# First raw-semaphore version of the whole DLRM tower: embedding gathers, two CIN layers and the top MLP, pipelined over five engines

A Trainium2 kernel in raw Bass, reviewed for correctness before it was run.

## The reference

~~~python
import numpy as np
import jax
import jax.numpy as jnp
def _softmax(x, axis=-1):
    return jax.nn.softmax(x, axis=axis)
def _gelu(x):
    return jax.nn.gelu(x, approximate=True)
def _silu(x):
    return jax.nn.silu(x)
def _sigmoid(x):
    return jax.nn.sigmoid(x)
def _layernorm(x, axis=-1, eps=1e-05):
    m = jnp.mean(x, axis=axis, keepdims=True)
    v = jnp.var(x, axis=axis, keepdims=True)
    return (x - m) / jnp.sqrt(v + eps)
def _scatter_add(tgt, idx, src, axis=0):
    return tgt.at[idx].add(src)
def _segment_sum(src, seg, n):
    return jax.ops.segment_sum(src, seg, n)
kernel_name = 'mk_dlrm_tower_d1_rec_r8_aa4b4a'
def setup_inputs(seed: int=0):
    np.random.seed(seed)
    _w = jnp.asarray
    def _rec_inputs():
        import jax
        import jax.numpy as jnp
        _tk = jax.random.key(seed)
        dense_ctx = jax.random.normal(jax.random.fold_in(_tk, 190), (1024, 16), jnp.float32)
        ids = jnp.stack([jax.random.randint(jax.random.fold_in(_tk, 200 + f), (1024,), 0, v, jnp.int32) for f, v in enumerate([12500, 1000, 125000, 1250, 125000, 1250, 1000, 1250, 1000, 125000, 125000, 125000, 1000, 12500, 1250, 12500, 125000, 12500, 12500, 12500, 12500, 1000, 12500, 1000, 12500, 1250, 12500, 1000, 1250, 1250, 1250, 1250])], axis=1)
        tbl_0 = 0.05 * jax.random.normal(jax.random.fold_in(_tk, 500 + 0), (12500, 32), jnp.float32)
        tbl_1 = 0.05 * jax.random.normal(jax.random.fold_in(_tk, 500 + 1), (1000, 32), jnp.float32)
        tbl_2 = 0.05 * jax.random.normal(jax.random.fold_in(_tk, 500 + 2), (125000, 32), jnp.float32)
        tbl_3 = 0.05 * jax.random.normal(jax.random.fold_in(_tk, 500 + 3), (1250, 32), jnp.float32)
        tbl_4 = 0.05 * jax.random.normal(jax.random.fold_in(_tk, 500 + 4), (125000, 32), jnp.float32)
        tbl_5 = 0.05 * jax.random.normal(jax.random.fold_in(_tk, 500 + 5), (1250, 32), jnp.float32)
        tbl_6 = 0.05 * jax.random.normal(jax.random.fold_in(_tk, 500 + 6), (1000, 32), jnp.float32)
        tbl_7 = 0.05 * jax.random.normal(jax.random.fold_in(_tk, 500 + 7), (1250, 32), jnp.float32)
        tbl_8 = 0.05 * jax.random.normal(jax.random.fold_in(_tk, 500 + 8), (1000, 32), jnp.float32)
        tbl_9 = 0.05 * jax.random.normal(jax.random.fold_in(_tk, 500 + 9), (125000, 32), jnp.float32)
        tbl_10 = 0.05 * jax.random.normal(jax.random.fold_in(_tk, 500 + 10), (125000, 32), jnp.float32)
        tbl_11 = 0.05 * jax.random.normal(jax.random.fold_in(_tk, 500 + 11), (125000, 32), jnp.float32)
        tbl_12 = 0.05 * jax.random.normal(jax.random.fold_in(_tk, 500 + 12), (1000, 32), jnp.float32)
        tbl_13 = 0.05 * jax.random.normal(jax.random.fold_in(_tk, 500 + 13), (12500, 32), jnp.float32)
        tbl_14 = 0.05 * jax.random.normal(jax.random.fold_in(_tk, 500 + 14), (1250, 32), jnp.float32)
        tbl_15 = 0.05 * jax.random.normal(jax.random.fold_in(_tk, 500 + 15), (12500, 32), jnp.float32)
        tbl_16 = 0.05 * jax.random.normal(jax.random.fold_in(_tk, 500 + 16), (125000, 32), jnp.float32)
        tbl_17 = 0.05 * jax.random.normal(jax.random.fold_in(_tk, 500 + 17), (12500, 32), jnp.float32)
        tbl_18 = 0.05 * jax.random.normal(jax.random.fold_in(_tk, 500 + 18), (12500, 32), jnp.float32)
        tbl_19 = 0.05 * jax.random.normal(jax.random.fold_in(_tk, 500 + 19), (12500, 32), jnp.float32)
        tbl_20 = 0.05 * jax.random.normal(jax.random.fold_in(_tk, 500 + 20), (12500, 32), jnp.float32)
        tbl_21 = 0.05 * jax.random.normal(jax.random.fold_in(_tk, 500 + 21), (1000, 32), jnp.float32)
        tbl_22 = 0.05 * jax.random.normal(jax.random.fold_in(_tk, 500 + 22), (12500, 32), jnp.float32)
        tbl_23 = 0.05 * jax.random.normal(jax.random.fold_in(_tk, 500 + 23), (1000, 32), jnp.float32)
        tbl_24 = 0.05 * jax.random.normal(jax.random.fold_in(_tk, 500 + 24), (12500, 32), jnp.float32)
        tbl_25 = 0.05 * jax.random.normal(jax.random.fold_in(_tk, 500 + 25), (1250, 32), jnp.float32)
        tbl_26 = 0.05 * jax.random.normal(jax.random.fold_in(_tk, 500 + 26), (12500, 32), jnp.float32)
        tbl_27 = 0.05 * jax.random.normal(jax.random.fold_in(_tk, 500 + 27), (1000, 32), jnp.float32)
        tbl_28 = 0.05 * jax.random.normal(jax.random.fold_in(_tk, 500 + 28), (1250, 32), jnp.float32)
        tbl_29 = 0.05 * jax.random.normal(jax.random.fold_in(_tk, 500 + 29), (1250, 32), jnp.float32)
        tbl_30 = 0.05 * jax.random.normal(jax.random.fold_in(_tk, 500 + 30), (1250, 32), jnp.float32)
        tbl_31 = 0.05 * jax.random.normal(jax.random.fold_in(_tk, 500 + 31), (1250, 32), jnp.float32)
        _rk = jax.random.fold_in(_tk, 7)
        W_top1 = 0.0606339 * jax.random.normal(jax.random.fold_in(_tk, 801), (272, 512), jnp.float32)
        W_top2 = 0.0441942 * jax.random.normal(jax.random.fold_in(_tk, 802), (512, 256), jnp.float32)
        W_top3 = 0.0625 * jax.random.normal(jax.random.fold_in(_tk, 803), (256, 1), jnp.float32)
        b_top1 = jnp.zeros((512,), jnp.float32)
        b_top2 = jnp.zeros((256,), jnp.float32)
        return (dense_ctx, ids, tbl_0, tbl_1, tbl_2, tbl_3, tbl_4, tbl_5, tbl_6, tbl_7, tbl_8, tbl_9, tbl_10, tbl_11, tbl_12, tbl_13, tbl_14, tbl_15, tbl_16, tbl_17, tbl_18, tbl_19, tbl_20, tbl_21, tbl_22, tbl_23, tbl_24, tbl_25, tbl_26, tbl_27, tbl_28, tbl_29, tbl_30, tbl_31, W_top1, b_top1, W_top2, b_top2, W_top3)
    dense_ctx, ids, tbl_0, tbl_1, tbl_2, tbl_3, tbl_4, tbl_5, tbl_6, tbl_7, tbl_8, tbl_9, tbl_10, tbl_11, tbl_12, tbl_13, tbl_14, tbl_15, tbl_16, tbl_17, tbl_18, tbl_19, tbl_20, tbl_21, tbl_22, tbl_23, tbl_24, tbl_25, tbl_26, tbl_27, tbl_28, tbl_29, tbl_30, tbl_31, W_top1, b_top1, W_top2, b_top2, W_top3 = _rec_inputs()
    def _L0_rec_setup():
        import jax, jax.numpy as jnp
        import numpy as np
        B, F, D = (512, 32, 32)
        LAYER_SIZE = [128, 128]
        def _cin_forward(inputs, filters):
            x0 = inputs
            prev = inputs
            outs = []
            for W in filters:
                z = jnp.einsum('bhd,bmd->bhmd', x0, prev)
                b, h, m, d = z.shape
                z = z.reshape(b, h * m, d)
                cur = jnp.einsum('bpd,pn->bnd', z, W[0])
                cur = jax.nn.relu(cur)
                prev = cur
                outs.append(cur)
            result = jnp.concatenate(outs, axis=1)
            return jnp.sum(result, axis=-1)
        key = jax.random.key(seed)
        k1, k2, k3 = jax.random.split(key, 3)
        inputs = jax.random.normal(k1, (B, F, D), dtype=jnp.float32)
        field_nums = [F] + LAYER_SIZE
        filter_0 = jax.random.normal(k2, (1, field_nums[0] * field_nums[0], field_nums[1]), dtype=jnp.float32) * 0.05
        filter_1 = jax.random.normal(k3, (1, field_nums[0] * field_nums[1], field_nums[2]), dtype=jnp.float32) * 0.05
        return {'inputs': inputs, 'filter_0': filter_0, 'filter_1': filter_1}
    _L0_rec_all = _L0_rec_setup()
    _L0_rec_in = {k: v for k, v in _L0_rec_all.items() if k in ('filter_0', 'filter_1')}
    del _L0_rec_all
    return {'dense_ctx': dense_ctx, 'ids': ids, 'tbl_0': tbl_0, 'tbl_1': tbl_1, 'tbl_2': tbl_2, 'tbl_3': tbl_3, 'tbl_4': tbl_4, 'tbl_5': tbl_5, 'tbl_6': tbl_6, 'tbl_7': tbl_7, 'tbl_8': tbl_8, 'tbl_9': tbl_9, 'tbl_10': tbl_10, 'tbl_11': tbl_11, 'tbl_12': tbl_12, 'tbl_13': tbl_13, 'tbl_14': tbl_14, 'tbl_15': tbl_15, 'tbl_16': tbl_16, 'tbl_17': tbl_17, 'tbl_18': tbl_18, 'tbl_19': tbl_19, 'tbl_20': tbl_20, 'tbl_21': tbl_21, 'tbl_22': tbl_22, 'tbl_23': tbl_23, 'tbl_24': tbl_24, 'tbl_25': tbl_25, 'tbl_26': tbl_26, 'tbl_27': tbl_27, 'tbl_28': tbl_28, 'tbl_29': tbl_29, 'tbl_30': tbl_30, 'tbl_31': tbl_31, 'W_top1': W_top1, 'b_top1': b_top1, 'W_top2': W_top2, 'b_top2': b_top2, 'W_top3': W_top3, 'L0_rec_filter_0': _L0_rec_in['filter_0'], 'L0_rec_filter_1': _L0_rec_in['filter_1']}
def reference(dense_ctx, ids, tbl_0, tbl_1, tbl_2, tbl_3, tbl_4, tbl_5, tbl_6, tbl_7, tbl_8, tbl_9, tbl_10, tbl_11, tbl_12, tbl_13, tbl_14, tbl_15, tbl_16, tbl_17, tbl_18, tbl_19, tbl_20, tbl_21, tbl_22, tbl_23, tbl_24, tbl_25, tbl_26, tbl_27, tbl_28, tbl_29, tbl_30, tbl_31, W_top1, b_top1, W_top2, b_top2, W_top3, L0_rec_filter_0, L0_rec_filter_1):
    import jax
    import jax.numpy as jnp
    def _L0_rec_ref(inputs, filter_0, filter_1):
        import jax, jax.numpy as jnp
        import numpy as np
        B, F, D = (512, 32, 32)
        LAYER_SIZE = [128, 128]
        def _cin_forward(inputs, filters):
            x0 = inputs
            prev = inputs
            outs = []
            for W in filters:
                z = jnp.einsum('bhd,bmd->bhmd', x0, prev)
                b, h, m, d = z.shape
                z = z.reshape(b, h * m, d)
                cur = jnp.einsum('bpd,pn->bnd', z, W[0])
                cur = jax.nn.relu(cur)
                prev = cur
                outs.append(cur)
            result = jnp.concatenate(outs, axis=1)
            return jnp.sum(result, axis=-1)
        return _cin_forward(inputs, (filter_0, filter_1))
    e = jnp.stack([tbl_0[ids[:, 0]], tbl_1[ids[:, 1]], tbl_2[ids[:, 2]], tbl_3[ids[:, 3]], tbl_4[ids[:, 4]], tbl_5[ids[:, 5]], tbl_6[ids[:, 6]], tbl_7[ids[:, 7]], tbl_8[ids[:, 8]], tbl_9[ids[:, 9]], tbl_10[ids[:, 10]], tbl_11[ids[:, 11]], tbl_12[ids[:, 12]], tbl_13[ids[:, 13]], tbl_14[ids[:, 14]], tbl_15[ids[:, 15]], tbl_16[ids[:, 16]], tbl_17[ids[:, 17]], tbl_18[ids[:, 18]], tbl_19[ids[:, 19]], tbl_20[ids[:, 20]], tbl_21[ids[:, 21]], tbl_22[ids[:, 22]], tbl_23[ids[:, 23]], tbl_24[ids[:, 24]], tbl_25[ids[:, 25]], tbl_26[ids[:, 26]], tbl_27[ids[:, 27]], tbl_28[ids[:, 28]], tbl_29[ids[:, 29]], tbl_30[ids[:, 30]], tbl_31[ids[:, 31]]], axis=1)
    z = _L0_rec_ref(e, L0_rec_filter_0, L0_rec_filter_1)
    z = z.reshape(z.shape[0], -1)
    h = jnp.concatenate([z, dense_ctx], axis=1)
    h = jnp.maximum(h @ W_top1 + b_top1, 0.0)
    h = jnp.maximum(h @ W_top2 + b_top2, 0.0)
    y = h @ W_top3
    return y
_drawn_inputs = setup_inputs
def setup_inputs(seed=0):
    import zlib
    import numpy as np
    out = dict(_drawn_inputs(seed))
    spreads = {'b_top1': (0.0, 0.435), 'b_top2': (0.0, 0.436)}
    factors = {'tbl_0': 5.965,
     'tbl_1': 6.23,
     'tbl_2': 6.149,
     'tbl_3': 6.333,
     'tbl_4': 6.126,
     'tbl_5': 6.085,
     'tbl_6': 5.827,
     'tbl_7': 6.257,
     'tbl_8': 6.092,
     'tbl_9': 5.845,
     'tbl_10': 5.87,
     'tbl_11': 6.112,
     'tbl_12': 6.104,
     'tbl_13': 5.743,
     'tbl_14': 6.287,
     'tbl_15': 6.109,
     'tbl_16': 6.289,
     'tbl_17': 6.354,
     'tbl_18': 6.251,
     'tbl_19': 6.498,
     'tbl_20': 5.757,
     'tbl_21': 5.97,
     'tbl_22': 6.108,
     'tbl_23': 5.99,
     'tbl_24': 5.995,
     'tbl_25': 6.0,
     'tbl_26': 5.956,
     'tbl_27': 6.05,
     'tbl_28': 6.463,
     'tbl_29': 6.352,
     'tbl_30': 5.985,
     'tbl_31': 5.897,
     'L0_rec_filter_1': 8.0}
    for name, (base, spread) in spreads.items():
        noise = np.random.default_rng([zlib.crc32(name.encode()), seed]).standard_normal(out[name].shape)
        drawn = base * np.exp(spread * noise) if base else spread * noise
        out[name] = jnp.asarray(drawn.astype(out[name].dtype))
    for name, factor in factors.items():
        out[name] = (out[name] * factor).astype(out[name].dtype)
    return out
~~~

## The kernel

A first version; none has passed the check yet.

The kernel processes 1024 rows in eight batch tiles and splits the 32 embedding dimensions into quads of four. Quad n is prepared while quad n-1 is mixed and quad n-2 is summed. Layer 1 folds the symmetric pair products into 33-cyclic shifts. Layer 2 uses hi/lo float32r matmuls, whose results ACT and DVE scale and Pool adds up. Pool also spreads the next batch tile's 32 table gathers over the current tile's eight mixing quads, so that they hide behind the arithmetic.

~~~python
from contextlib import ExitStack
from typing import NamedTuple
import numpy as np
import concourse.bass as bass
from concourse import mybir
P = 128
F32 = mybir.dt.float32
F32R = mybir.dt.float32r
I32 = mybir.dt.int32
U32 = mybir.dt.uint32
ALU = mybir.AluOpType
ACT = mybir.ActivationFunctionType
AX = mybir.AxisListType.X
FIELDS = 32
DIM = 32
BATCH = 1024
UNITS = 128
DENSE = 16
HID1, HID2 = 512, 256
BTILES = BATCH // P
QD = 4
QUADS = DIM // QD
ITERS = BTILES * QUADS
CYCLE = FIELDS + 1
LAST_SHIFT = CYCLE // 2
SHIFTS = P // FIELDS
CHUNKS = LAST_SHIFT // SHIFTS + 1
COPIES = 5
ROUNDS = CHUNKS + 1
GROUP = 4
STEPS = QD * FIELDS // GROUP
BANKS = STEPS // 2
TILE_BANKS = BANKS // QD
MACS = BANKS * GROUP
SLOTS = 8
POOL_OPS = 6
MLP_PE, MLP_ACT = 4, 9
class Quad(NamedTuple):
    n: object
    bt: object
    q: object
    prepares: bool
    mixes: bool
    sums: bool
    opens: bool
    closes: bool
def quads(engine):
    yield Quad(0, 0, 0, True, False, False, True, False)
    yield Quad(1, 0, 1, True, True, False, False, False)
    with engine.Fori(2, QUADS) as q:
        yield Quad(q, 0, q, True, True, True, False, False)
    with engine.Fori(1, BTILES) as bt:
        yield Quad(bt * QUADS, bt, 0, True, True, True, True, False)
        yield Quad(bt * QUADS + 1, bt, 1, True, True, True, False, True)
        with engine.Fori(2, QUADS) as q:
            yield Quad(bt * QUADS + q, bt, q, True, True, True, False, False)
    yield Quad(ITERS, BTILES, 0, False, True, True, True, False)
    yield Quad(ITERS + 1, BTILES, 1, False, False, True, False, True)
def wait(engine, semaphore, count):
    if isinstance(count, int) and count <= 0:
        return
    engine.wait_ge(semaphore, count)
def build_program(nc, dense, ids, tables, w1t, b1t, w2t, b2t, w3t, filter0, filter1, out):
    ctx = ExitStack()
    with ctx:
        def sb(name, shape, dt=F32):
            return ctx.enter_context(nc.sbuf_tensor(name, shape, dt))
        def ps(name):
            return ctx.enter_context(nc.psum_tensor(name, [P, 512], F32))
        def sem(name):
            return ctx.enter_context(nc.semaphore(name))
        ids_sb = sb("ids_sb", [P, BTILES, FIELDS], I32)
        idx_now = sb("idx_now", [P, FIELDS], I32)
        e_land = sb("e_land", [P, FIELDS, DIM])
        e_cur = sb("e_cur", [P, DIM, CYCLE])
        run32 = sb("run32", [P, QD, SHIFTS, FIELDS])
        run33 = sb("run33", [P, QD, COPIES, CYCLE])
        x0 = sb("x0", [P, QD, FIELDS])
        ident = sb("ident", [P, P])
        fold_a = sb("fold_a", [P, CHUNKS, UNITS])
        fold_b = sb("fold_b", [P, CHUNKS, UNITS])
        w0 = sb("w0", [P, CHUNKS, UNITS])
        base_t = sb("base_t", [P, 512])
        pairs = sb("pairs", [P, 2, 512])
        cur1 = sb("cur1", [P, 512])
        cur1_hi = sb("cur1_hi", [P, 512], F32R)
        cur1_lo = sb("cur1_lo", [P, 512], F32R)
        w1_raw = sb("w1_raw", [P, FIELDS * UNITS])
        w1_hi = sb("w1_hi", [P, FIELDS * UNITS], F32R)
        w1_lo = sb("w1_lo", [P, FIELDS * UNITS], F32R)
        mac = sb("mac", [P, 2, 2, UNITS])
        prod = sb("prod", [P, SLOTS, GROUP * UNITS])
        sum_a = sb("sum_a", [P, GROUP * UNITS])
        sum_b = sb("sum_b", [P, GROUP * UNITS])
        sum_c = sb("sum_c", [P, 2 * UNITS])
        sum_d = sb("sum_d", [P, 2 * UNITS])
        cur2 = sb("cur2", [P, QD, UNITS])
        acc1 = sb("acc1", [P, QD, P])
        acc2 = sb("acc2", [P, QD, UNITS])
        sum1 = sb("sum1", [P, P])
        sum2 = sb("sum2", [P, UNITS])
        dense_sb = sb("dense_sb", [P, BTILES, DENSE])
        dense_now = sb("dense_now", [P, DENSE])
        in2_t = sb("in2_t", [P, P])
        in3_t = sb("in3_t", [DENSE, P])
        top1 = sb("top1", [P, 2, HID1])
        top1_d = sb("top1_d", [DENSE, HID1])
        top2 = sb("top2", [P, HID1 // P, HID2])
        top3 = sb("top3", [P, HID2 // P])
        bias1 = sb("bias1", [P, HID1 // P])
        bias2 = sb("bias2", [P, HID2 // P])
        h1_t = sb("h1_t", [P, HID1 // P, P])
        h2_t = sb("h2_t", [P, HID2 // P, P])
        y_sb = sb("y_sb", [1, BATCH])
        mix = [ps(f"mix{i}") for i in range(4)]
        trans = [ps(f"trans{i}") for i in range(2)]
        cur1_ps = ps("cur1_ps")
        mlp_ps = ps("mlp_ps")
        ids_loaded = sem("ids_loaded")
        idx_ready = sem("idx_ready")
        gathered = sem("gathered")
        land_copied = sem("land_copied")
        fold_loaded = sem("fold_loaded")
        fold_zeroed = sem("fold_zeroed")
        zero_field = sem("zero_field")
        w0_ready = sem("w0_ready")
        w1_loaded = [sem(f"w1_loaded{i}") for i in range(4)]
        w1_hi_ready = sem("w1_hi_ready")
        w1_lo_ready = sem("w1_lo_ready")
        mlp_loaded = sem("mlp_loaded")
        dense_loaded = sem("dense_loaded")
        ident_steps = sem("ident_steps")
        quad_staged = sem("quad_staged")
        x0_staged = sem("x0_staged")
        transposed = sem("transposed")
        base_ready = sem("base_ready")
        pairs_ready = sem("pairs_ready")
        layer1_done = sem("layer1_done")
        cur1_ready = sem("cur1_ready")
        hi_ready = sem("hi_ready")
        lo_ready = sem("lo_ready")
        mix_done = sem("mix_done")
        macs_done = sem("macs_done")
        prods_done = sem("prods_done")
        pool_done = sem("pool_done")
        acc1_added = sem("acc1_added")
        acc1_closed = sem("acc1_closed")
        acc1_zeroed = sem("acc1_zeroed")
        acc2_added = sem("acc2_added")
        acc2_closed = sem("acc2_closed")
        acc2_zeroed = sem("acc2_zeroed")
        dense_ready = sem("dense_ready")
        mlp_pe = sem("mlp_pe")
        mlp_act = sem("mlp_act")
        stored = sem("stored")
        block = ctx.enter_context(nc.Block())
        w1_view = filter1[0].rearrange("(h m) n -> m h n", m=UNITS)
        w0_view = filter0[0]
        W1_PART = FIELDS * UNITS // 4
        def fold_loads():
            for shift in range(LAST_SHIFT + 1):
                t = shift // SHIFTS
                s = SHIFTS - 1 - shift % SHIFTS if t < CHUNKS - 1 else 0
                for m0, m1, turn in ((0, FIELDS - shift, 0), (CYCLE - shift, FIELDS, CYCLE)):
                    if m0 >= m1:
                        continue
                    a0 = (m0 + shift - turn) * FIELDS + m0
                    b0 = m0 * FIELDS + m0 + shift - turn
                    span = (m1 - m0 - 1) * (FIELDS + 1) + 1
                    rows = slice(FIELDS * s + m0, FIELDS * s + m1)
                    yield fold_a[rows, t, :], w0_view[a0:a0 + span:FIELDS + 1, :]
                    if shift:
                        yield fold_b[rows, t, :], w0_view[b0:b0 + span:FIELDS + 1, :]
        N_FOLD = len(list(fold_loads()))
        @block.sync
        def _(sp):
            sp.dma_start(ids_sb[:], ids.rearrange("(t p) f -> p t f", p=P)).then_inc(ids_loaded, 16)
            sp.wait_ge(fold_zeroed, 2)
            for dst, src in fold_loads():
                sp.dma_start(dst, src).then_inc(fold_loaded, 16)
            sp.dma_start(dense_sb[:], dense.rearrange("(t p) c -> p t c", p=P)).then_inc(dense_loaded, 16)
            sp.dma_start(top1[:], w1t[0:2 * P, :].rearrange("(k p) n -> p k n", p=P)).then_inc(mlp_loaded, 16)
            sp.dma_start(top1_d[:], w1t[2 * P:2 * P + DENSE, :]).then_inc(mlp_loaded, 16)
            sp.dma_start(top2[:], w2t.rearrange("(k p) n -> p k n", p=P)).then_inc(mlp_loaded, 16)
            with nc.allow_non_contiguous_dma(reason="a few hundred words"):
                sp.dma_start(top3[:], w3t.rearrange("(k p) o -> p (k o)", p=P)).then_inc(mlp_loaded, 16)
                sp.dma_start(bias1[:], b1t.rearrange("(k p) -> p k", p=P)).then_inc(mlp_loaded, 16)
                sp.dma_start(bias2[:], b2t.rearrange("(k p) -> p k", p=P)).then_inc(mlp_loaded, 16)
            sp.wait_ge(mlp_act, MLP_ACT * BTILES)
            sp.dma_start(out.rearrange("b o -> o b"), y_sb[:]).then_inc(stored, 16)
            sp.wait_ge(stored, 16)
        @block.gpsimd
        def _(pool):
            def set_indices(bt):
                nc.gpsimd.tensor_copy(idx_now[:], ids_sb[:, bt, :]).then_inc(idx_ready, 1)
                pool.wait_ge(idx_ready, bt + 1)
            def gather(f):
                nc.gpsimd.indirect_dma_start(
                    out=e_land[:, f, :], out_offset=None, in_=tables[f],
                    in_offset=bass.IndirectOffsetOnAxis(ap=idx_now[:, f:f + 1].bitcast(U32), axis=0),
                ).then_inc(gathered, 16)
            pool.wait_ge(ids_loaded, 16)
            set_indices(0)
            for f in range(FIELDS):
                gather(f)
            nc.gpsimd.memset(ident[:], 0.0).then_inc(ident_steps, 1)
            pool.wait_ge(ident_steps, 1)
            nc.gpsimd.affine_select(out=ident[:], in_=ident[:], compare_op=ALU.not_equal, fill=1.0,
                                    base=0, pattern=[[-1, P]], channel_multiplier=1).then_inc(ident_steps, 1)
            def add_products(quad, j):
                tile = (quad.n - 1) * QD + j
                ops = tile * POOL_OPS
                slot = [(j * TILE_BANKS + i) % SLOTS for i in range(TILE_BANKS)]
                wait(pool, pool_done, ops - POOL_OPS + 3)
                pool.wait_ge(prods_done, tile * 16 + 2 * GROUP)
                nc.gpsimd.tensor_tensor(sum_a[:], prod[:, slot[0], :], prod[:, slot[1], :],
                                        ALU.add).then_inc(pool_done, 1)
                pool.wait_ge(prods_done, tile * 16 + 4 * GROUP)
                nc.gpsimd.tensor_tensor(sum_b[:], prod[:, slot[2], :], prod[:, slot[3], :],
                                        ALU.add).then_inc(pool_done, 1)
                pool.wait_ge(pool_done, ops + 2)
                nc.gpsimd.tensor_tensor(sum_a[:], sum_a[:], sum_b[:], ALU.add).then_inc(pool_done, 1)
                pool.wait_ge(pool_done, ops + 3)
                nc.gpsimd.tensor_tensor(sum_c[:], sum_a[:, 0:2 * UNITS], sum_a[:, 2 * UNITS:],
                                        ALU.add).then_inc(pool_done, 1)
                pool.wait_ge(pool_done, ops + 4)
                pool.wait_ge(macs_done, (tile + 1) * 16)
                nc.gpsimd.tensor_tensor(sum_d[:], sum_c[:], mac[:, j % 2, :, :].rearrange("p a n -> p (a n)"),
                                        ALU.add).then_inc(pool_done, 1)
                pool.wait_ge(pool_done, ops + 5)
                if j == 0:
                    wait(pool, acc2_added, quad.n - 2 if isinstance(quad.n, int) and quad.n < 2 else quad.n - 1)
                nc.gpsimd.tensor_tensor(cur2[:, j, :], sum_d[:, 0:UNITS], sum_d[:, UNITS:],
                                        ALU.add).then_inc(pool_done, 1)
            def mix_quad(quad, fields):
                for j in range(QD):
                    add_products(quad, j)
                    for f in fields[j::QD]:
                        gather(f)
            def mix_batch_tile(bt, gathers):
                for q in range(QUADS):
                    if gathers and q == 0:
                        pool.wait_ge(land_copied, bt + 1)
                        pool.wait_ge(gathered, 16 * FIELDS * (bt + 1))
                        set_indices(bt + 1)
                    fields = list(range(q * QD, (q + 1) * QD)) if gathers else []
                    mix_quad(Quad(bt * QUADS + q + 1, bt, q, True, True, True, False, False), fields)
            mix_batch_tile(0, True)
            with pool.Fori(1, BTILES - 1) as bt:
                mix_batch_tile(bt, True)
            mix_batch_tile(BTILES - 1, False)
        @block.scalar
        def _(act):
            for i in range(4):
                part = slice(i * W1_PART, (i + 1) * W1_PART)
                act.dma_start(w1_raw[:, part].rearrange("p (h n) -> p h n", n=UNITS),
                              w1_view[:, i * FIELDS // 4:(i + 1) * FIELDS // 4, :]).then_inc(w1_loaded[i], 16)
            for i in range(4):
                part = slice(i * W1_PART, (i + 1) * W1_PART)
                act.wait_ge(w1_loaded[i], 16)
                nc.scalar.activation(w1_hi[:, part], w1_raw[:, part], ACT.Copy).then_inc(w1_hi_ready, 1)
            act.wait_ge(mlp_loaded, 16 * 6)
            def multiply(quad, a):
                n = quad.n
                bank = (n - 1) * BANKS + a
                j = a // TILE_BANKS
                if a == 0 or a == BANKS // 2:
                    act.wait_ge(x0_staged, 2 * n - 1 if a == 0 else 2 * n)
                act.wait_ge(mix_done, (n - 1) * STEPS + 2 * a + 2)
                wait(act, pool_done, ((n - 1) * QD + j - 2) * POOL_OPS + (1 if a % TILE_BANKS < 2 else 2))
                for i in range(GROUP):
                    h = (a % TILE_BANKS) * 2 * GROUP + GROUP + i
                    nc.scalar.activation(prod[:, a % SLOTS, i * UNITS:(i + 1) * UNITS],
                                         mix[(2 * a + 1) % 4][:, i * UNITS:(i + 1) * UNITS], ACT.Copy,
                                         scale=x0[:, j, h:h + 1]).then_inc(prods_done, 1)
            def split_high(n, half):
                act.wait_ge(cur1_ready, n + 1)
                wait(act, mix_done, (n - 1) * STEPS + (half + 1) * STEPS // 2)
                cols = slice(half * 256, half * 256 + 256)
                nc.scalar.activation(cur1_hi[:, cols], cur1[:, cols], ACT.Copy).then_inc(hi_ready, 1)
            def copy_base(n):
                act.wait_ge(transposed, n * ROUNDS + 1)
                wait(act, pairs_ready, n * CHUNKS)
                nc.scalar.activation(base_t[:], trans[0][:], ACT.Copy).then_inc(base_ready, 1)
            def finish_layer1(n):
                act.wait_ge(layer1_done, (n + 1) * CHUNKS)
                wait(act, lo_ready, 2 * n)
                wait(act, acc1_added, n)
                wait(act, hi_ready, 2 * n)
                nc.scalar.activation(cur1[:], cur1_ps[:], ACT.Relu).then_inc(cur1_ready, 1)
                split_high(n, 0)
            def mlp_stage(bt, k):
                u = bt - 1
                act.wait_ge(mlp_pe, u * MLP_PE + k + 1)
                if k == 0:
                    nc.scalar.activation(in2_t[:], mlp_ps[:, 0:P], ACT.Copy).then_inc(mlp_act, 1)
                    nc.scalar.activation(in3_t[:], mlp_ps[0:DENSE, P:2 * P], ACT.Copy).then_inc(mlp_act, 1)
                elif k == 1:
                    for c in range(HID1 // P):
                        nc.scalar.activation(h1_t[:, c, :], mlp_ps[:, c * P:(c + 1) * P], ACT.Relu,
                                             bias=bias1[:, c:c + 1]).then_inc(mlp_act, 1)
                elif k == 2:
                    for c in range(HID2 // P):
                        nc.scalar.activation(h2_t[:, c, :], mlp_ps[:, c * P:(c + 1) * P], ACT.Relu,
                                             bias=bias2[:, c:c + 1]).then_inc(mlp_act, 1)
                else:
                    nc.scalar.activation(y_sb[0:1, bass.ds(u * P, P)], mlp_ps[0:1, 0:P],
                                         ACT.Copy).then_inc(mlp_act, 1)
            for quad in quads(act):
                n = quad.n
                if not quad.mixes:
                    if quad.prepares:
                        copy_base(n)
                        finish_layer1(n)
                    else:
                        for k in range(MLP_PE):
                            mlp_stage(quad.bt, k)
                    continue
                for a in range(BANKS):
                    multiply(quad, a)
                    if a == 1:
                        split_high(n - 1, 1)
                    if quad.prepares and a == 3:
                        copy_base(n)
                    if quad.prepares and a == 11:
                        finish_layer1(n)
                    if quad.closes and a in (8, 10, 12, 14):
                        mlp_stage(quad.bt, (a - 8) // 2)
        @block.vector
        def _(dve):
            nc.vector.memset(fold_a[:], 0.0).then_inc(fold_zeroed, 1)
            nc.vector.memset(fold_b[:], 0.0).then_inc(fold_zeroed, 1)
            nc.vector.memset(acc1[:], 0.0).then_inc(acc1_zeroed, 1)
            nc.vector.memset(acc2[:], 0.0).then_inc(acc2_zeroed, 1)
            nc.vector.memset(e_cur[:, :, FIELDS], 0.0).then_inc(zero_field, 1)
            dve.wait_ge(fold_loaded, 16 * N_FOLD)
            nc.vector.tensor_tensor(w0[:, 0:4, :], fold_a[:, 0:4, :], fold_b[:, 0:4, :],
                                    ALU.add).then_inc(w0_ready, 1)
            nc.vector.tensor_tensor(w0[0:FIELDS, 4, :], fold_a[0:FIELDS, 4, :], fold_b[0:FIELDS, 4, :],
                                    ALU.add).then_inc(w0_ready, 1)
            for i in range(4):
                part = slice(i * W1_PART, (i + 1) * W1_PART)
                dve.wait_ge(w1_hi_ready, i + 1)
                nc.vector.tensor_tensor(w1_lo[:, part], w1_raw[:, part], w1_hi[:, part].bitcast(F32),
                                        ALU.subtract).then_inc(w1_lo_ready, 1)
            dve.wait_ge(dense_loaded, 16)
            def open_batch_tile(bt):
                dve.wait_ge(gathered, 16 * FIELDS * (bt + 1))
                wait(dve, quad_staged, 2 * bt * QUADS)
                nc.vector.tensor_copy(e_cur[:, :, 0:FIELDS],
                                      e_land[:].rearrange("p f d -> p d f")).then_inc(land_copied, 1)
            def stage_quad(quad):
                n = quad.n
                dve.wait_ge(land_copied, quad.bt + 1)
                wait(dve, transposed, n * ROUNDS)
                wait(dve, x0_staged, 2 * n)
                now = e_cur[:, bass.ds(quad.q * QD, QD), :].unsqueeze(2)
                nc.vector.tensor_copy(run32[:], now[:, :, :, 0:FIELDS].to_broadcast(
                    (P, QD, SHIFTS, FIELDS))).then_inc(quad_staged, 1)
                nc.vector.tensor_copy(run33[:], now.to_broadcast((P, QD, COPIES, CYCLE))).then_inc(quad_staged, 1)
            def stage_x0(n, half):
                dve.wait_ge(quad_staged, 2 * n + 1)
                wait(dve, prods_done, (n - 1) * MACS + (half + 1) * MACS // 2)
                wait(dve, macs_done, (n - 1) * MACS + (half + 1) * MACS // 2)
                nc.vector.tensor_copy(x0[:, 2 * half:2 * half + 2, :],
                                      run32[:, 2 * half:2 * half + 2, 0, :]).then_inc(x0_staged, 1)
            def multiply_pairs(n, t):
                rows = P if t < CHUNKS - 1 else FIELDS
                dve.wait_ge(transposed, n * ROUNDS + t + 2)
                if t == 0:
                    dve.wait_ge(base_ready, n + 1)
                wait(dve, layer1_done, n * CHUNKS + max(t - 1, 0))
                nc.vector.tensor_tensor(pairs[0:rows, t % 2, :], trans[(t + 1) % 2][0:rows, :],
                                        base_t[0:rows, :], ALU.mult).then_inc(pairs_ready, 1)
            def split_low(n, half):
                dve.wait_ge(hi_ready, 2 * n + half + 1)
                wait(dve, mix_done, (n - 1) * STEPS + (half + 1) * STEPS // 2)
                cols = slice(half * 256, half * 256 + 256)
                nc.vector.tensor_tensor(cur1_lo[:, cols], cur1[:, cols], cur1_hi[:, cols].bitcast(F32),
                                        ALU.subtract).then_inc(lo_ready, 1)
            def add_acc1(n, bt):
                dve.wait_ge(cur1_ready, n + 1)
                dve.wait_ge(acc1_zeroed, bt + 1)
                wait(dve, acc1_added, n)
                flat = acc1[:].rearrange("p j b -> p (j b)")
                nc.vector.tensor_tensor(flat, flat, cur1[:], ALU.add).then_inc(acc1_added, 1)
            def close_acc1(bt):
                dve.wait_ge(acc1_added, bt * QUADS)
                wait(dve, mlp_pe, MLP_PE * (bt - 1))
                nc.vector.tensor_reduce(sum1[:], acc1[:].rearrange("p j b -> p b j"), AX,
                                        ALU.add).then_inc(acc1_closed, 1)
                if not isinstance(bt, int):
                    dve.wait_ge(acc1_closed, bt)
                    nc.vector.memset(acc1[:], 0.0).then_inc(acc1_zeroed, 1)
            def add_acc2(quad):
                n = quad.n
                dve.wait_ge(pool_done, (n - 1) * QD * POOL_OPS)
                dve.wait_ge(acc2_zeroed, quad.bt if quad.opens or quad.closes else quad.bt + 1)
                wait(dve, acc2_added, n - 2)
                nc.vector.scalar_tensor_tensor(acc2[:], cur2[:], 0.0, acc2[:], ALU.max,
                                               ALU.add).then_inc(acc2_added, 1)
            def close_acc2(n, bt):
                dve.wait_ge(acc2_added, n - 1)
                wait(dve, mlp_pe, MLP_PE * (bt - 1))
                nc.vector.tensor_reduce(sum2[:], acc2[:].rearrange("p j n -> p n j"), AX,
                                        ALU.add).then_inc(acc2_closed, 1)
                nc.vector.tensor_copy(dense_now[:], dense_sb[:, bt - 1, :]).then_inc(dense_ready, 1)
                if not isinstance(bt, int):
                    dve.wait_ge(acc2_closed, bt)
                    nc.vector.memset(acc2[:], 0.0).then_inc(acc2_zeroed, 1)
            def multiply_add(n, e):
                j = e // TILE_BANKS
                if e == 0 or e == BANKS // 2:
                    dve.wait_ge(x0_staged, 2 * n - 1 if e == 0 else 2 * n)
                dve.wait_ge(mix_done, (n - 1) * STEPS + 2 * e + 1)
                if e % TILE_BANKS == 0:
                    wait(dve, pool_done, ((n - 1) * QD + j - 2) * POOL_OPS + 5)
                for i in range(GROUP):
                    k = (e % TILE_BANKS) * GROUP + i
                    h = (e % TILE_BANKS) * 2 * GROUP + i
                    src = mix[(2 * e) % 4][:, i * UNITS:(i + 1) * UNITS]
                    dst = mac[:, j % 2, i % 2, :]
                    scale = x0[:, j, h:h + 1]
                    if k < 2:
                        nc.vector.tensor_scalar(dst, src, scale, None, ALU.mult).then_inc(macs_done, 1)
                    else:
                        dve.wait_ge(macs_done, (n - 1) * MACS + e * GROUP + i - 1)
                        nc.vector.scalar_tensor_tensor(dst, src, scale, dst, ALU.mult,
                                                       ALU.add).then_inc(macs_done, 1)
            for quad in quads(dve):
                n = quad.n
                if not quad.mixes:
                    if quad.prepares:
                        open_batch_tile(0)
                        stage_quad(quad)
                        stage_x0(n, 0)
                        for t in range(CHUNKS):
                            multiply_pairs(n, t)
                        split_low(n, 0)
                        add_acc1(n, quad.bt)
                    else:
                        add_acc2(quad)
                        close_acc2(n, quad.bt)
                    continue
                for e in range(BANKS):
                    multiply_add(n, e)
                    if e == 1:
                        stage_x0(n - 1, 1)
                        if quad.opens:
                            if quad.prepares:
                                open_batch_tile(quad.bt)
                            close_acc1(quad.bt)
                        if quad.prepares:
                            stage_quad(quad)
                    if e == 2:
                        split_low(n - 1, 1)
                    if quad.sums and e == 6:
                        add_acc2(quad)
                        if quad.closes:
                            close_acc2(n, quad.bt)
                    if quad.prepares:
                        if e in (4, 6, 8, 9, 10):
                            multiply_pairs(n, (4, 6, 8, 9, 10).index(e))
                        if e == 13:
                            stage_x0(n, 0)
                            split_low(n, 0)
                        if e == 15:
                            add_acc1(n, quad.bt)
        @block.tensor
        def _(pe):
            def run(d, r):
                if r == 0:
                    return run32[:, d, :, :].rearrange("p s m -> p (s m)")
                start = SHIFTS * (r - 1) + SHIFTS - 1 if r < CHUNKS else LAST_SHIFT
                return run33[:, d, :, :].rearrange("p c f -> p (c f)")[:, start:start + (P if r < CHUNKS else FIELDS)]
            def transpose_round(n, r):
                if r == 0:
                    pe.wait_ge(quad_staged, 2 * n + 2)
                    wait(pe, pairs_ready, n * CHUNKS - 1)
                elif r == 1:
                    wait(pe, pairs_ready, n * CHUNKS)
                elif r == 2:
                    pe.wait_ge(base_ready, n + 1)
                else:
                    pe.wait_ge(pairs_ready, n * CHUNKS + r - 2)
                rows = FIELDS if r == CHUNKS else P
                for d in range(QD):
                    op = nc.tensor.transpose(trans[r % 2][0:rows, d * P:(d + 1) * P], run(d, r), ident[:])
                op.then_inc(transposed, 1)
            def layer1(n, t):
                rows = FIELDS if t == CHUNKS - 1 else P
                pe.wait_ge(pairs_ready, n * CHUNKS + t + 1)
                if t == 0:
                    wait(pe, cur1_ready, n)
                nc.tensor.matmul(cur1_ps[:], w0[0:rows, t, :], pairs[0:rows, t % 2, :],
                                 start=(t == 0), stop=(t == CHUNKS - 1)).then_inc(layer1_done, 1)
            def layer2(n, s):
                j, k = divmod(s, STEPS // QD)
                if k == 0 and j % 2 == 0:
                    pe.wait_ge(lo_ready, 2 * n - 1 if j == 0 else 2 * n)
                bank = (n - 1) * BANKS + s // 2
                wait(pe, prods_done if s % 2 else macs_done, (bank - 1) * GROUP)
                hi, lo = cur1_hi[:, j * P:(j + 1) * P], cur1_lo[:, j * P:(j + 1) * P]
                cols = slice(k * GROUP * UNITS, (k + 1) * GROUP * UNITS)
                nc.tensor.matmul(mix[s % 4][:], hi, w1_hi[:, cols], start=True, stop=False)
                nc.tensor.matmul(mix[s % 4][:], hi, w1_lo[:, cols], start=False, stop=False)
                nc.tensor.matmul(mix[s % 4][:], lo, w1_hi[:, cols], start=False, stop=True).then_inc(mix_done, 1)
            def mlp_stage(bt, k):
                u = bt - 1
                if k == 0:
                    pe.wait_ge(acc2_closed, bt)
                    pe.wait_ge(dense_ready, bt)
                    wait(pe, mlp_act, u * MLP_ACT)
                    nc.tensor.transpose(mlp_ps[:, 0:P], sum2[:], ident[:])
                    nc.tensor.transpose(mlp_ps[0:DENSE, P:2 * P], dense_now[:], ident[:]).then_inc(mlp_pe, 1)
                elif k == 1:
                    pe.wait_ge(acc1_closed, bt)
                    pe.wait_ge(mlp_act, u * MLP_ACT + 2)
                    for c in range(HID1 // P):
                        cols = slice(c * P, (c + 1) * P)
                        nc.tensor.matmul(mlp_ps[:, cols], top1[:, 0, cols], sum1[:], start=True, stop=False)
                        nc.tensor.matmul(mlp_ps[:, cols], top1[:, 1, cols], in2_t[:], start=False, stop=False)
                        op = nc.tensor.matmul(mlp_ps[:, cols], top1_d[:, cols], in3_t[:], start=False, stop=True)
                    op.then_inc(mlp_pe, 1)
                elif k == 2:
                    pe.wait_ge(mlp_act, u * MLP_ACT + 6)
                    for c in range(HID2 // P):
                        cols = slice(c * P, (c + 1) * P)
                        for i in range(HID1 // P):
                            op = nc.tensor.matmul(mlp_ps[:, cols], top2[:, i, cols], h1_t[:, i, :],
                                                  start=(i == 0), stop=(i == HID1 // P - 1))
                    op.then_inc(mlp_pe, 1)
                else:
                    pe.wait_ge(mlp_act, u * MLP_ACT + 8)
                    for i in range(HID2 // P):
                        op = nc.tensor.matmul(mlp_ps[0:1, 0:P], top3[:, i:i + 1], h2_t[:, i, :],
                                              start=(i == 0), stop=(i == HID2 // P - 1))
                    op.then_inc(mlp_pe, 1)
            ROUND_AT = {6: 0, 7: 1, 10: 2, 13: 3, 16: 4, 19: 5}
            LAYER1_AT = {12: 0, 15: 1, 19: 2, 21: 3, 23: 4}
            MLP_AT = {17: 0, 20: 1, 24: 2, 28: 3}
            pe.wait_ge(ident_steps, 2)
            for quad in quads(pe):
                n = quad.n
                if not quad.mixes:
                    if quad.prepares:
                        pe.wait_ge(w0_ready, 2)
                        for r in range(ROUNDS):
                            transpose_round(n, r)
                            if r >= 2:
                                layer1(n, r - 2)
                        layer1(n, CHUNKS - 1)
                        pe.wait_ge(w1_lo_ready, 4)
                        pe.wait_ge(mlp_loaded, 16 * 6)
                    else:
                        for k in range(MLP_PE):
                            mlp_stage(quad.bt, k)
                    continue
                for s in range(STEPS):
                    if quad.prepares and s in ROUND_AT:
                        transpose_round(n, ROUND_AT[s])
                    if quad.prepares and s in LAYER1_AT:
                        layer1(n, LAYER1_AT[s])
                    if quad.closes and s in MLP_AT:
                        mlp_stage(quad.bt, MLP_AT[s])
                    layer2(n, s)
def kernel(**inputs):
    import concourse.bacc as bacc
    from concourse.bass_utils import run_bass_kernel_spmd
    nc = bacc.Bacc("TRN2", target_bir_lowering=False, num_devices=1)
    names = (["dense_ctx", "ids"] + [f"tbl_{f}" for f in range(FIELDS)]
             + ["W_top1", "b_top1", "W_top2", "b_top2", "W_top3", "L0_rec_filter_0", "L0_rec_filter_1"])
    arrays, aps = {}, {}
    for name in names:
        a = np.ascontiguousarray(inputs[name])
        arrays[f"in_{name}"] = a
        aps[name] = nc.dram_tensor(f"in_{name}", a.shape, mybir.dt.from_np(a.dtype), kind="ExternalInput").ap()
    out = nc.dram_tensor("out_y", (BATCH, 1), F32, kind="ExternalOutput").ap()
    build_program(nc, aps["dense_ctx"], aps["ids"], [aps[f"tbl_{f}"] for f in range(FIELDS)],
                  aps["W_top1"], aps["b_top1"], aps["W_top2"], aps["b_top2"], aps["W_top3"],
                  aps["L0_rec_filter_0"], aps["L0_rec_filter_1"], out)
    result = run_bass_kernel_spmd(nc, [arrays], core_ids=[0])
    return result.results[0]["out_y"]
~~~

## The check

The check is the build for the chip, then a run in the instruction-level simulator with its race detector on. The run must end, and the outputs must be finite and agree with the reference within bounds. The ways it can end:

A. it passes
B. a data race: two accesses to the same memory (SBUF, PSUM or DRAM) that nothing orders, a PSUM bank conflict among them
C. a semaphore race: a wait that different increments can meet, or an increment or clear that is not ordered with a wait and can change what the wait sees
D. deadlock or hang: instructions wait on each other for ever, whether the build finds the cycle, the simulator stops, or the run times out
E. NaN or inf turns up in an output or on the way
F. wrong values: finite, but they differ from the reference by more than the check allows
G. a read of memory that was never written or still holds another tile's data, or an access out of bounds
H. the build refuses the kernel: no space, an operand or instruction that the hardware rules do not allow, or a check of the builder such as low-precision accumulation
I. the chip stops the program with an error

## The review, before the run

**Least trusted place: the gathers for the next batch tile against `open_batch_tile`.**

Pool runs `mix_batch_tile(bt, True)` for q = 0..7 with `quad.n = bt * QUADS + q + 1`. It issues fields `range(q * QD, (q + 1) * QD)`, one after each `add_products(quad, j)`. For bt = 0 and q = 7, n is 8. Fields 28..31 of batch tile 1 are therefore issued only behind the products of tiles 28..31.

DVE at Quad n = 8 (`opens`, bt = 1) runs `multiply_add(8, 0)` and `multiply_add(8, 1)`. At `e == 1` it calls `open_batch_tile(1)`, which executes `dve.wait_ge(gathered, 16 * FIELDS * (bt + 1))`, a wait for 1024.

- Gathers issued by then: 32 at the start plus 4 × 7 = 28, so `gathered` stops at 960.
- Field 28 needs `add_products(n=8, j=0)`, tile 28. That waits for `prods_done` 464 and `macs_done` (28+1)·16 = 464.
- DVE is parked after e = 1, so `macs_done` is 448 + 8 = 456. Only e = 2 and e = 3, behind the parked wait, would bring 464.
- PE reaches s = 6, where `transpose_round(8, 0)` waits for `quad_staged` 18. DVE issues that staging after the parked wait. `mix_done` stays at 224 + 6 = 230.
- ACT finishes a = 2 (`prods_done` 460). At a = 3 it needs `mix_done` 232.
- Pool therefore stops at its second add, which needs `prods_done` 464.

The cycle is DVE → gathers 28..31 → Pool → macs and prods → DVE. Each engine's stream is in order and nothing else increments these semaphores. The gathers should all have been issued by the quad before the one that opens the next tile.

**Checked and found safe before that point**

- Gather buffers: `set_indices(bt + 1)` waits for `land_copied` and for all of `gathered`, so `idx_now` and `e_land` are free when rewritten.
- `trans` banks: round 2 waits for `base_ready`; rounds 3 to 5 wait for `n * CHUNKS + r - 2`; rounds 0 and 1 of the next quad wait for n·5−1 and n·5. Each matches the last reader.
- `pairs`: slot t % 2 waits for `layer1_done` n·5 + max(t−1, 0), which covers its last matmul.
- `mix` banks: step s waits for `(bank - 1) * GROUP`, exactly the reader of step s−4. ACT reads odd banks and DVE even ones.
- `cur1`, `cur1_hi`, `cur1_lo`: `finish_layer1` waits for both lo and both hi halves and for `acc1_added`. The halves wait for `mix_done` at 16 and 32 of the correct quad.
- `prod` slots are released by Pool op 1 or 2 of tile−2, and `mac` by op 5 of tile−2.
- `sum_a` to `sum_d` are covered by the running `pool_done` waits. `cur2` is held by `acc2_added`.
- `x0`: each half waits for the products and macs that read it.
- The prepare order in quads 1 to 7 has no cycle: `ROUND_AT` and `LAYER1_AT` against DVE e = 4, 6, 8, 9, 10 and ACT a = 3 and 11 all resolve forwards.
- Pair folding: start 4(r−1)+3 with stride 32 over a period of 33 gives shift 4(r−1)+3−s, the row order of `fold_loads`. Its 63 loads match `N_FOLD`, and unwritten rows hold the memset zeros.
- Shared DMA semaphores (`fold_loaded`, `mlp_loaded`, `gathered`) are waited on only at full counts. The `w1` parts have one semaphore each.
- `zero_field` is never waited on. The reader in `stage_quad` waits for the later DVE `land_copied`, so in-order completion covers it.
- Space: roughly 130 KiB per partition by tile sizes, and eight PSUM tiles of one bank each. The Trainium skill's PSUM page gives eight banks, so they fit.
- MLP counts agree: 2+4+2+1 = `MLP_ACT`, and 9·8 = 72 is SP's final wait.

**Remaining doubt:** a builder objection, such as the positional arguments of `tensor_reduce`, or a detector that wants a wait for `zero_field`, would come before the hang.

Chances: A 2%, B 3%, C 1%, D 88%, E 0.5%, F 1%, G 0.5%, H 3.5%, I 0.5%.

Forecast: D

## The result

The version deadlocked.

~~~text
DeadlockException: Deadlock detected!
simulate(): machine quiescent with 8 timeline(s) still parked — deadlock:
  core 0 I-125: parked on SemWait { wait: SyncWait { sync_type: semaphore, id: 138, ant_name: Some("mlp_act"), wait_mode: sem_ge_imm, wait_value: Some(72), wait_reg: None }, receive_overhead_ns: 0 }
  core 0 I-2899: parked on SemWait { wait: SyncWait { sync_type: semaphore, id: 126, ant_name: Some("mix_done"), wait_mode: sem_ge_reg, wait_value: None, wait_reg: Some("Activation_tmp_2896") }, receive_overhead_ns: 4 }
  core 0 I-722: parked on SemWait { wait: SyncWait { sync_type: semaphore, id: 128, ant_name: Some("prods_done"), wait_mode: sem_ge_imm, wait_value: Some(464), wait_reg: None }, receive_overhead_ns: 35 }
  core 0 I-724: parked on DeviceAcquire { device: Engine { engine: Pool, component: WAIT_STAGE }, role: OTHER, parts: DeviceParts { mask: 65535, mode: 0 } }
  core 0 I-726: parked on DeviceAcquire { device: Engine { engine: Pool, component: WAIT_STAGE }, role: OTHER, parts: DeviceParts { mask: 65535, mode: 0 } }
  core 0 I-7286: parked on SemWait { wait: SyncWait { sync_type: semaphore, id: 102, ant_name: Some("gathered"), wait_mode: sem_ge_reg, wait_value: None, wait_reg: Some("DVE_tmp_4308") }, receive_overhead_ns: 11 }
  core 0 I-728: parked on DeviceAcquire { device: Engine { engine: Pool, component: WAIT_STAGE }, role: OTHER, parts: DeviceParts { mask: 65535, mode: 0 } }
  core 0 I-7328: parked on SemWait { wait: SyncWait { sync_type: semaphore, id: 117, ant_name: Some("quad_staged"), wait_mode: sem_ge_reg, wait_value: None, wait_reg: Some("PE_tmp_6194") }, receive_overhead_ns: 12 }
  Core 0: PL waits for ACT, ACT waits for PE, PE waits for DVE, DVE waits for PL.
  The program has branches, so an instruction said to be still to come may never run.
  Core 0: PL is stuck at I-722 (TensorTensor, kernel.py:219): prods_done (Sem128) is 460 and must be >= 464. ACT I-2865 (Activation, kernel.py:273) adds 1 on each pass of its loop, and ACT is stuck in that loop at I-2899; 255 more instructions would add to it.
  Core 0: ACT is stuck at I-2899 (EventSemaphore, just before kernel.py:273): mix_done (Sem126) is 230 and must be >= 232. PE I-6167 (Matmult, kernel.py:507) adds 1 on each pass of its loop, and PE is stuck in that loop at I-7328; 127 more instructions would add to it.
  Core 0: PE is stuck at I-7328 (FusedRegOps, just before kernel.py:488): quad_staged (Sem117) is 16 and must be >= 18. DVE I-4331 (TensorCopy, kernel.py:358) would add 1, but comes 7 instructions after I-7286, where DVE is stuck; 5 more instructions would add to it.
[cut]
~~~

## The repair

A later version passed the same check. Against the failing version:

~~~diff
--- before.py
+++ after.py
@@ -243,7 +243,7 @@
                         pool.wait_ge(land_copied, bt + 1)
                         pool.wait_ge(gathered, 16 * FIELDS * (bt + 1))
                         set_indices(bt + 1)
-                    fields = list(range(q * QD, (q + 1) * QD)) if gathers else []
+                    fields = list(range(2 * q * QD, 2 * (q + 1) * QD)) if gathers and q < QUADS // 2 else []
                     mix_quad(Quad(bt * QUADS + q + 1, bt, q, True, True, True, False, False), fields)
             mix_batch_tile(0, True)
             with pool.Fori(1, BTILES - 1) as bt:
~~~

## Why

**The fault.** Pool spreads the next batch tile's gathers over all eight mixing quads with `fields = list(range(q * QD, (q + 1) * QD)) if gathers else []`. In `mix_quad`, each `gather(f)` stands after `add_products(quad, j)`. For bt = 0 and q = 7 the quad has n = 8, so field 28 stands behind tile (8−1)·4 + 0 = 28.

DVE opens batch tile 1 in that same quad. Its stream runs `multiply_add(8, 0)` and `multiply_add(8, 1)`, then `open_batch_tile(1)`, and only then `stage_quad` and `multiply_add(8, 2)`. `open_batch_tile(1)` waits for `gathered` at 16·32·2 = 1024.

**How the run stops.** By the code, Pool has issued 32 gathers at the start and 4·7 = 28 in q = 0 to 6. That brings `gathered` to 60·16 = 960 and no further.

1. DVE waits for `gathered` (I-7286). The missing four gathers stand in Pool's stream behind the adds of tiles 28 to 31.
2. Pool's second add of tile 28 needs `prods_done` at 28·16 + 16 = 464 (I-722). ACT has finished a = 0, 1 and 2, so the count is 448 + 12 = 460, as printed.
3. ACT, before its four products of a = 3, waits for `mix_done` at 7·32 + 2·3 + 2 = 232 (I-2899). PE has finished s = 0 to 5, so the count is 230, as printed.
4. PE, before `layer2` of s = 6, runs `transpose_round(8, 0)`, which waits for `quad_staged` at 18 (I-7328). The count is 16, from quads 0 to 7. DVE's `stage_quad` for quad 8 stands after the parked wait.

The printed cycle is the same: "PL waits for ACT, ACT waits for PE, PE waits for DVE, DVE waits for PL." SP, waiting for `mlp_act` 72, and the Pool instructions held at WAIT_STAGE are only victims.

Two more waits would have closed the circle had `prods_done` risen. The fifth add of tile 28 needs `macs_done` 464, and DVE has given 448 + 8 = 456. The sixth needs `acc2_added` 7; by quad 7 DVE has given 6, and the seventh comes from `add_acc2` at `e == 6` of quad 8. Both lie behind the same DVE wait.

**The repair.** The new range `range(2 * q * QD, 2 * (q + 1) * QD)` issues eight fields per quad, two after each tile. For bt = 0 the last ones, 27 and 31, stand behind tile 15, in quad n = 4. That tile needs `prods_done` and `macs_done` of 256 and, at its quad's j = 0, `acc2_added` 3. DVE, ACT and PE supply all of that before DVE reaches quad 8, so the edge from DVE's wait back to itself is gone. The later batch tiles follow the same pattern.

The guard `q < QUADS // 2` belongs to the change: for q ≥ 4 the doubled range would name fields 32 to 63, which do not exist. No line of the diff is unrelated. It changes the issue order and removes no wait, so it cures the fault rather than silencing the check. `e_land` stays protected, because `pool.wait_ge(land_copied, bt + 1)` at q = 0 still precedes every gather of the next tile.

**Not settled.** The value of `gathered` does not appear in the printed part of the message; 960 and 1024 come from the code. Finishing the gathers by q = 6 should suffice by the same counting, but that was not run. Nor is it shown what the earlier burst costs or saves in time.

## On a chip

Yes, by the code: each engine would sit for ever at the same semaphore wait, since only instructions behind the parked waits could raise the counts. The Trainium skill's page on debugging hangs names unsatisfiable semaphore waits as a kernel-level cause of hangs and describes the execute timeout that follows. It was not run on a chip.

## The review in hindsight

The review named the cause, the four engines and the letter. The deciding step was to write both sides with the same quad number: Pool's q = 7 is `quad.n` = 8, and DVE's `opens` quad of bt = 1 is also n = 8. From there it placed the gathers behind the products of tile 28 and the products behind DVE's wait. Its counts 460, 464, 230, 232 and 18 all match the tool's message.

One omission did not affect the result. For tile 28 it gave only `prods_done` and `macs_done`: "That waits for `prods_done` 464 and `macs_done` (28+1)·16 = 464." The sixth add also waits for `acc2_added` 7, which DVE gives only at `e == 6` of the same quad. That wait alone would have kept field 28 from being issued.

The doubts it kept, about the arguments of `tensor_reduce` and the unwaited `zero_field`, are answered by the passing version, whose diff touches neither.

## What to carry to other kernels

When one engine spreads prefetches between its compute steps, find the last prefetch and list every wait that stands before it in that engine's stream. Then find the consumer's wait for the full count, and check that everything the last prefetch needs is produced before that wait, not after it. Translate both loops to one common trip number first: a tile that is opened early in a quad on one engine may still be finishing its loads late in the same quad on another. Here, ending the prefetch four quads earlier broke the cycle without touching any wait; when a prefetch is moved earlier, check also that the wait that frees its buffer still stands before the first load.
